# A change to a kernel

A Trainium2 kernel in raw Bass. Each change is traced through the code before it is run; then its result is given, and at the end why.

## The inputs

From the reference program:

~~~python
kernel_name = 'mk_recurrent_d1_jaxref_r8_af526f'
_drawn_inputs = setup_inputs
def setup_inputs(seed: int=0):
    np.random.seed(seed)
    _w = jnp.asarray
    def _L0_attn_setup():
        import jax, jax.numpy as jnp
        import numpy as np
        B_SZ, T, D_MODEL, N_STATE = (4, 512, 128, 32)
        D_FF = (int(8 / 3 * D_MODEL) + 7) // 8 * 8
        EPS = 1e-06
        def _rmsnorm(x, w):
            rms = jnp.sqrt(jnp.mean(x * x, axis=-1, keepdims=True) + EPS)
            return x / rms * w
        key = jax.random.key(seed)
        ks = jax.random.split(key, 8)
        return {'x': jax.random.normal(ks[0], (B_SZ, T, D_MODEL), dtype=jnp.float32), 'log_lambda': jax.random.normal(ks[1], (N_STATE,), dtype=jnp.float32) * 0.5 + 3.0, 'B_w': jax.random.normal(ks[2], (N_STATE, D_MODEL), dtype=jnp.float32) / np.sqrt(D_MODEL), 'C_w': jax.random.normal(ks[3], (D_MODEL, N_STATE), dtype=jnp.float32) / np.sqrt(N_STATE), 'D_skip': jnp.zeros((D_MODEL,), dtype=jnp.float32), 'ssm_norm_w': jnp.ones((D_MODEL,), dtype=jnp.float32), 'ffn_norm_w': jnp.ones((D_MODEL,), dtype=jnp.float32), 'w1': jax.random.normal(ks[4], (D_FF, D_MODEL), dtype=jnp.float32) / np.sqrt(D_MODEL), 'w2': jax.random.normal(ks[5], (D_MODEL, D_FF), dtype=jnp.float32) / np.sqrt(D_FF), 'w3': jax.random.normal(ks[6], (D_FF, D_MODEL), dtype=jnp.float32) / np.sqrt(D_MODEL)}
    _L0_attn_in = _L0_attn_setup()
    def _L0_ffn_setup():
        import jax, jax.numpy as jnp
        import numpy as np
        E = 8
        D = 128
        H = 256
        TOP_K = 2
        key = jax.random.key(seed)
        k_x, k_g, k_w1, k_w2 = jax.random.split(key, 4)
        B, S = (4, 256)
        inp = {'input': jax.random.normal(k_x, (B, S, D), dtype=jnp.float32), 'Wg': jax.random.normal(k_g, (D, E), dtype=jnp.float32) * 0.02, 'W1': jax.random.normal(k_w1, (E, D, H), dtype=jnp.float32) * 0.02, 'b1': jnp.zeros((E, H), dtype=jnp.float32), 'W2': jax.random.normal(k_w2, (E, H, D), dtype=jnp.float32) * 0.02, 'b2': jnp.zeros((E, D), dtype=jnp.float32)}
        return inp
    _L0_ffn_in = _L0_ffn_setup()
    _d = {'L0_attn_x': _L0_attn_in['x'], 'L0_attn_log_lambda': _L0_attn_in['log_lambda'], 'L0_attn_B_w': _L0_attn_in['B_w'], 'L0_attn_C_w': _L0_attn_in['C_w'], 'L0_attn_D_skip': _L0_attn_in['D_skip'], 'L0_attn_ssm_norm_w': _L0_attn_in['ssm_norm_w'], 'L0_attn_ffn_norm_w': _L0_attn_in['ffn_norm_w'], 'L0_attn_w1': _L0_attn_in['w1'], 'L0_attn_w2': _L0_attn_in['w2'], 'L0_attn_w3': _L0_attn_in['w3'], 'L0_ffn_Wg': _L0_ffn_in['Wg'], 'L0_ffn_W1': _L0_ffn_in['W1'], 'L0_ffn_b1': _L0_ffn_in['b1'], 'L0_ffn_W2': _L0_ffn_in['W2'], 'L0_ffn_b2': _L0_ffn_in['b2']}
    _x0 = _d['L0_attn_x']
    _d['L0_attn_x'] = jax.random.normal(jax.random.fold_in(jax.random.key(seed), 1), (16, 512, 128), dtype=_x0.dtype)
    del _x0
    return _d
def setup_inputs(seed=0):
    import zlib
    import numpy as np
    out = dict(_drawn_inputs(seed))
    spreads = {'L0_attn_D_skip': (0.0, 0.8),
     'L0_attn_ssm_norm_w': (1.0, 0.6),
     'L0_attn_ffn_norm_w': (1.0, 0.6),
     'L0_ffn_b1': (0.0, 0.313),
     'L0_ffn_b2': (0.0, 0.1)}
    factors = {}
    for name, (base, spread) in spreads.items():
        noise = np.random.default_rng([zlib.crc32(name.encode()), seed]).standard_normal(out[name].shape)
        drawn = base * np.exp(spread * noise) if base else spread * noise
        out[name] = jnp.asarray(drawn.astype(out[name].dtype))
    for name, factor in factors.items():
        out[name] = (out[name] * factor).astype(out[name].dtype)
    return out
~~~

## The kernel

This version passes the check below. Parts that the changes do not touch are left out, as marked.

~~~python
from collections import namedtuple
from contextlib import ExitStack
import concourse.bass as bass
from concourse import mybir
P = 128
D = 128
B = 16
T = 512
TT = T // P
NS = 32
FF = 344
FC = (FF + P - 1) // P
E = 8
# ... lines 14 to 18 left out
AHEAD = 3
FIRST = AHEAD + 1
STEPS = 6
LN_EPS = 1e-5
RMS_EPS = 1e-6
# ... lines 24 to 28 left out
Group = namedtuple("Group", "n half parity")
def after(g):
    return Group(g.n + 1, g.half + g.parity, 1 - g.parity)
def hidden_rows(s):
    return P if s < ES else min(P, FF - (s - ES) // 2 * P)
def build(nc, x, log_lambda, B_w, C_w, D_skip, ssm_norm_w, ffn_norm_w, w1, w2, w3, Wg, W1, b1, W2, b2, out):
    x_v = x.rearrange("b (j p) d -> b p j d", p=P)
    out_v = out.rearrange("b (j p) d -> b p j d", p=P)
    with ExitStack() as ctx:
        def sb(name, shape, dt=F32):
            return ctx.enter_context(nc.sbuf_tensor(name, shape, dt))
        def psum(name, shape):
            return ctx.enter_context(nc.psum_tensor(name, shape, F32))
        def sem(name):
            return ctx.enter_context(nc.semaphore(name))
        W1_raw = sb("W1_raw", [P, E, H])
        W1_row0 = sb("W1_row0", [P, E, H])
        W2_raw = sb("W2_raw", [P, E, HC, D])
        Wg_raw = sb("Wg_raw", [P, E])
        Wg_row0 = sb("Wg_row0", [P, E])
        w1_raw = sb("w1_raw", [P, FC, D])
        w3_raw = sb("w3_raw", [P, FC, D])
        w2_raw = sb("w2_raw", [P, FF])
        Bw_raw = sb("Bw_raw", [NS, D])
        Cw_raw = sb("Cw_raw", [D, NS])
        vec_rows = sb("vec_rows", [E + 3, D])
# ... lines 55 to 61 stand in the diff
        w13T_lo = [sb("w1T_lo", [P, FF], F32R), sb("w3T_lo", [P, FF], F32R)]
        w2T = sb("w2T", [P, FC, D])
        w2T_hi, w2T_lo = sb("w2T_hi", [P, FC, D], F32R), sb("w2T_lo", [P, FC, D], F32R)
        BT = sb("BT", [P, P])
        BT_hi, BT_lo = sb("BT_hi", [P, P], F32R), sb("BT_lo", [P, P], F32R)
        CT = sb("CT", [NS, D])
        C_stack = sb("C_stack", [3 * NS, D], F32R)
        vecT = sb("vecT", [P, E + 3])
        D_w = sb("D_w", [P, 1])
        lam_tanh, lam = sb("lam_tanh", [NS, 1]), sb("lam", [NS, 1])
# ... lines 72 to 81 stand in the diff
        rstd2, msq, msq_eps, rrms = sb("rstd2", [P, TT]), sb("msq", [P, TT]), sb("msq_eps", [P, TT]), sb("rrms", [P, TT])
        xn_tok, u_tok = sb("xn_tok", [P, TT, D]), sb("u_tok", [P, TT, D])
        xn_hi = [sb(f"xn_hi{i}", [P, T], F32R) for i in range(2)]
        xn_lo = [sb(f"xn_lo{i}", [P, T], F32R) for i in range(2)]
        u_hi, u_lo = sb("u_hi", [P, T], F32R), sb("u_lo", [P, T], F32R)
        du, base = sb("du", [P, T]), sb("base", [P, T])
        logits = sb("logits", [P, TT, E])
        top, top_i = sb("top", [P, TT, 8]), sb("top_i", [P, TT, 8], U32)
        gap, gap_tanh = sb("gap", [P, TT]), sb("gap_tanh", [P, TT])
        score = [sb(f"score{k}", [P, TT]) for k in range(2)]
        chosen = [sb(f"chosen{k}", [P, TT, E]) for k in range(2)]
        part = [sb(f"part{k}", [P, TT, E]) for k in range(2)]
        s_tok = sb("s_tok", [P, TT, E])
        s_row = sb("s_row", [E, T])
        s_b = [sb(f"s_b{i}", [P, T]) for i in range(4)]
        hs = sb("hs", [NS, T])
        hs_stack = sb("hs_stack", [3 * NS, T], F32R)
        x1 = [sb(f"x1_{i}", [P, T]) for i in range(2)]
        x1_sq = sb("x1_sq", [P, T])
        z_msq, z_r = sb("z_msq", [P, TT]), sb("z_r", [P, TT])
        r_row, r_b = sb("r_row", [1, T]), sb("r_b", [P, T])
# ... lines 103 to 112 left out
        m0, m1 = psum("m0", [P, T]), psum("m1", [P, T])
        x_loaded = [sem("x_even_loaded"), sem("x_odd_loaded")]
        small_loaded, ffn_loaded = sem("small_loaded"), sem("ffn_loaded")
        W1_loaded, b1_loaded, W2_loaded = sem("W1_loaded"), sem("b1_loaded"), sem("W2_loaded")
        stored = sem("stored")
        pool_consts, dve_consts, ident_made = sem("pool_consts"), sem("dve_consts"), sem("ident_made")
        lam_done, wt_t = sem("lam_done"), sem("wt_t")
        small_wt, small_hi, small_lo = sem("small_wt"), sem("small_hi"), sem("small_lo")
        ffn_wt, ffn_hi, ffn_lo = sem("ffn_wt"), sem("ffn_hi"), sem("ffn_lo")
# ... lines 122 to 128 stand in the diff
        xn_hi_done, du_done = sem("xn_hi_done"), sem("du_done")
        xn_lo_done, u_lo_done, base_done = sem("xn_lo_done"), sem("u_lo_done"), sem("base_done")
        bias_row = sem("bias_row")
        logits_mm, bu_mm, s_t = sem("logits_mm"), sem("bu_mm"), sem("s_t")
        route_step, gap_done, s_tok_done = sem("route_step"), sem("gap_done"), sem("s_tok_done")
        tanh_done, s_row_done = sem("tanh_done"), sem("s_row_done")
        s_b_done = [sem(f"s_b{i}_done") for i in range(4)]
        hs_done, hs_lo_done, hs_hi_done = sem("hs_done"), sem("hs_lo_done"), sem("hs_hi_done")
        c_mm, x1_done, sq_done, ms_mm = sem("c_mm"), sem("x1_done"), sem("sq_done"), sem("ms_mm")
        z_msq_done, z_r_done, r_t, r_row_done = sem("z_msq_done"), sem("z_r_done"), sem("r_t"), sem("r_row_done")
        r_b_done, z_done, z_hi_done, z_lo_done = sem("r_b_done"), sem("z_done"), sem("z_hi_done"), sem("z_lo_done")
        hid_mm, y_mm = sem("hid_mm"), sem("y_mm")
        h_hi_done, h_lo_done = sem("h_hi_done"), sem("h_lo_done")
        gate_done, gv_done, gv_hi_done, gv_lo_done = sem("gate_done"), sem("gv_done"), sem("gv_hi_done"), sem("gv_lo_done")
        y_scaled, moe_added = sem("y_scaled"), sem("moe_added")
        moe_silu_done, s_sum_done, sg_done, sg_t, out_done = sem("moe_silu_done"), sem("s_sum_done"), sem("sg_done"), sem("sg_t"), sem("out_done")
        def bank(g, s):
            return (g.parity * SLOTS + s) % 4
        def y_bank(g, k):
            return (g.parity * YS + k) % 2
# ... lines 149 to 157 left out
        def time_slots(g, last):
            for c in range(FIRST, SLOTS):
                yield g, c
            if not last:
                for c in range(FIRST):
                    yield after(g), c
        def ahead(g, c, by, last):
            if c + by < SLOTS:
                return g, c + by
            return None if last else (after(g), c + by - SLOTS)
        block = ctx.enter_context(nc.Block())
        @block.sync
        def _(sp):
            def load(g):
                passed(sp, x_loaded[g.parity], g.half * 16)
                sp.dma_start(x_all[:, bass.ds(g.n, 1), :, :].rearrange("p o j d -> p (o j) d"),
                             x_v[bass.ds(g.n, 1)].rearrange("o p j d -> p (o j) d")).then_inc(x_loaded[g.parity], 16)
# ... lines 175 to 179 left out
            def broadcast_r(g):
                sp.wait_ge(r_row_done, g.n + 1)
                sp.dma_start(r_b[:], r_row[:].unsqueeze(1).to_broadcast([1, P, T])).then_inc(r_b_done, 16)
            def store(g):
                sp.wait_ge(out_done, g.n + 1)
                sp.dma_start(out_v[bass.ds(g.n, 1)].rearrange("o p j d -> p (o j) d"),
                             x_all[:, bass.ds(g.n, 1), :, :].rearrange("p o j d -> p (o j) d")).then_inc(stored, 16)
            g0 = Group(0, 0, 0)
            load(g0)
            load(after(g0))
            sp.wait_ge(W1_shift, 1)
# ... lines 191 to 198 stand in the diff
                    broadcast_score(after(g), (c - 19) // 2)
            for c in range(FIRST):
                slot(g0, c, False)
            def step(g, last):
                if not isinstance(g.n, int):
# ... lines 204 to 211 stand in the diff
        @block.gpsimd
        def _(pool):
            nc.gpsimd.memset(ident[:], 0.0).then_inc(ident_made, 1)
            pool.wait_ge(ident_made, 1)
            nc.gpsimd.affine_select(out=ident[:], in_=ident[:], compare_op=ALU.not_equal, fill=1.0, base=0,
                                    pattern=[[-1, P]], channel_multiplier=1).then_inc(ident_made, 1)
            nc.gpsimd.memset(minus_half[:], -0.5)
            nc.gpsimd.memset(ones[:], 1.0).then_inc(pool_consts, 1)
            pool.wait_ge(pool_consts, 1)
            def rstd_pow(g):
                pool.wait_ge(var_done, g.n + 1)
                nc.gpsimd.tensor_tensor(rstd[:], var_eps[:], minus_half[:], ALU.pow).then_inc(rstd_done, 1)
            def rrms_pow(g):
                pool.wait_ge(msq_done, g.n + 1)
                nc.gpsimd.tensor_tensor(rrms[:], msq_eps[:], minus_half[:], ALU.pow).then_inc(rrms_done, 1)
            def bias_rows(g):
                pool.wait_ge(pool_consts, 1)
                pool.wait_ge(xn_lo_done, g.n + 1)
                nc.gpsimd.memset(xn_hi[g.parity][0:1, :].bitcast(F32), 1.0)
                nc.gpsimd.memset(xn_lo[g.parity][0:1, :].bitcast(F32), 0.0).then_inc(bias_row, 1)
            def add_expert(g, e):
                if e >= 2:
# ... lines 234 to 242 stand in the diff
            g0 = Group(0, 0, 0)
# ... lines 244 to 271 stand in the diff
            act.dma_start(Wg_raw[:], Wg).then_inc(small_loaded, 16)
            act.dma_start(Wg_row0[:], Wg[0:1, :].to_broadcast([P, E])).then_inc(small_loaded, 16)
            act.dma_start(Bw_raw[:], B_w).then_inc(small_loaded, 16)
            act.dma_start(Cw_raw[:], C_w).then_inc(small_loaded, 16)
            act.dma_start(vec_rows[0:E, :], b2).then_inc(small_loaded, 16)
# ... lines 277 to 279 left out
            act.dma_start(W1_raw[:], W1.rearrange("e d h -> d e h")).then_inc(W1_loaded, 16)
            act.dma_start(W1_row0[:], W1[:, 0:1, :].rearrange("e d h -> d e h").to_broadcast([P, E, H])).then_inc(W1_loaded, 16)
            act.dma_start(W2_raw[:], W2.rearrange("e (c p) d -> p e c d", p=P)).then_inc(W2_loaded, 16)
            full = FF // P * P
            for w, raw in ((w1, w1_raw), (w3, w3_raw)):
# ... lines 285 to 293 stand in the diff
            def xn_high(g):
                act.wait_ge(xn_t, g.n + 1)
                nc.scalar.activation(xn_hi[g.parity][:], m0[:], ACT.Copy).then_inc(xn_hi_done, 1)
            def u_high(g):
                act.wait_ge(u_t, g.n + 1)
                nc.scalar.activation(u_hi[:], m1[:], ACT.Copy)
                nc.scalar.activation(du[:], m1[:], ACT.Copy, scale=D_w[:, 0:1]).then_inc(du_done, 1)
            def gap_to_tanh(g):
                act.wait_ge(gap_done, g.n + 1)
                nc.scalar.activation(gap_tanh[:], gap[:], ACT.Tanh, scale=0.5).then_inc(tanh_done, 1)
            def hs_high(g):
                act.wait_ge(hs_done, g.n + 1)
                nc.scalar.activation(hs_stack[0:NS, :], hs[:], ACT.Copy)
                nc.scalar.activation(hs_stack[2 * NS:3 * NS, :], hs[:], ACT.Copy).then_inc(hs_hi_done, 1)
            def score_rows(g):
# ... lines 309 to 311 left out
                nc.scalar.activation(s_row[:], m0[0:E, :], ACT.Copy).then_inc(s_row_done, 1)
            def square(g):
                act.wait_ge(x1_done, g.n + 1)
                nc.scalar.activation(x1_sq[:], x1[g.parity][:], ACT.Square).then_inc(sq_done, 1)
            def r_rows(g):
                act.wait_ge(r_t, g.n + 1)
                nc.scalar.activation(r_row[:], m0[0:1, :], ACT.Copy).then_inc(r_row_done, 1)
            def z_high(g):
                act.wait_ge(z_done, g.n + 1)
                nc.scalar.activation(z_hi[:], z[:], ACT.Copy).then_inc(z_hi_done, 1)
            def evacuate(g, s):
# ... lines 323 to 327 left out
                elif s % 2 == 0:
                    act.wait_ge(hid_mm, g.n * SLOTS + s + 1)
                    nc.scalar.activation(gate[0:k, :], hid[b][0:k, :], ACT.Silu).then_inc(gate_done, 1)
                else:
                    act.wait_ge(gv_done, g.n * FC + f + 1)
                    nc.scalar.activation(h_hi[b][0:k, :], gv[f % 2][0:k, :], ACT.Copy).then_inc(gv_hi_done, 1)
            def moe_gate(g):
# ... lines 335 to 346 stand in the diff
            u_high(g0)
            act.wait_ge(b1_loaded, 16)
            nc.scalar.activation(W1_hi[:], W1_raw[:], ACT.Copy).then_inc(W1_hi_done, 1)
            hs_high(g0)
            gap_to_tanh(g0)
            act.wait_ge(W2_loaded, 16)
            nc.scalar.activation(W2_hi[:], W2_raw[:], ACT.Copy).then_inc(W2_hi_done, 1)
            score_rows(g0)
# ... lines 355 to 362 stand in the diff
            for c in range(FC):
                k = hidden_rows(ES + 2 * c)
                last = nc.scalar.activation(w2T_hi[0:k, c, :], w2T[0:k, c, :], ACT.Copy)
            last.then_inc(ffn_hi, 1)
            def slot(g, c, last):
                n = after(g) if c >= FIRST else g
# ... lines 369 to 399 stand in the diff
            for e in range(E):
                nc.vector.memset(expert_no[:, :, e:e + 1], float(e))
            nc.vector.memset(BT[:], 0.0)
            nc.vector.memset(lam_b[:], 1.0)
            nc.vector.memset(C_stack[:].bitcast(F32), 0.0).then_inc(dve_consts, 1)
            dve.wait_ge(dve_consts, 1)
            def statistics(g):
                dve.wait_ge(dve_consts, 1)
                dve.wait_ge(x_loaded[g.parity], g.half * 16 + 16)
                for j in range(TT):
                    last = nc.vector.bn_stats(bn[:, j, :], x_all[:, bass.ds(g.n, 1), j, :].rearrange("p o d -> p (o d)"))
# ... lines 411 to 413 left out
                nc.vector.tensor_tensor(mean_sum[:], half[1], half[4], ALU.add)
                nc.vector.tensor_tensor(mean_gap[:], half[1], half[4], ALU.subtract)
                nc.vector.tensor_tensor(square_sum[:], half[2], half[5], ALU.add).then_inc(stats_step, 1)
                dve.wait_ge(stats_step, g.n * STEPS + 2)
                nc.vector.tensor_scalar(mean[:], mean_sum[:], 0.5, None, ALU.mult)
                nc.vector.scalar_tensor_tensor(gap_square[:], mean_gap[:], 0.25, mean_gap[:], ALU.mult,
                                               ALU.mult).then_inc(stats_step, 1)
                dve.wait_ge(stats_step, g.n * STEPS + 3)
                nc.vector.scalar_tensor_tensor(var[:], square_sum[:], 1.0 / D, gap_square[:], ALU.mult,
                                               ALU.add).then_inc(stats_step, 1)
                dve.wait_ge(stats_step, g.n * STEPS + 4)
# ... lines 425 to 441 stand in the diff
                                        ALU.subtract).then_inc(xn_lo_done, 1)
            def u_low(g):
                dve.wait_ge(du_done, g.n + 1)
# ... lines 445 to 453 stand in the diff
                nc.vector.tensor_tensor_scan(hs[:], lam_b[:], m1[0:NS, :], 0.0, ALU.mult, ALU.add).then_inc(hs_done, 1)
            def route_top(g):
                for j in range(TT):
                    last = nc.vector.max(top[:, j, :], logits[:, j, :])
                last.then_inc(route_step, 1)
                dve.wait_ge(route_step, g.n * 6 + 2)
                nc.vector.tensor_tensor(gap[:], top[:, :, 0], top[:, :, 1], ALU.subtract).then_inc(gap_done, 1)
                for j in range(TT):
                    last = nc.vector.max_index(top_i[:, j, :], top[:, j, :], logits[:, j, :])
                last.then_inc(route_step, 1)
                dve.wait_ge(route_step, g.n * 6 + 3)
                for k in range(2):
                    last = nc.vector.tensor_tensor(chosen[k][:], top_i[:, :, k:k + 1].to_broadcast([P, TT, E]),
                                                   expert_no[:], ALU.is_equal)
                last.then_inc(route_step, 1)
            def route_scores(g):
                dve.wait_ge(tanh_done, g.n + 1)
                for k, sign in enumerate((0.5, -0.5)):
                    last = nc.vector.tensor_scalar(score[k][:], gap_tanh[:], sign, 0.5, ALU.mult, ALU.add)
                last.then_inc(route_step, 1)
                dve.wait_ge(route_step, g.n * 6 + 5)
                for k in range(2):
                    last = nc.vector.tensor_tensor(part[k][:], chosen[k][:],
                                                   score[k][:].unsqueeze(2).to_broadcast([P, TT, E]), ALU.mult)
# ... lines 478 to 496 stand in the diff
                if s < ES:
                    dve.wait_ge(h_hi_done, g.n * ES + s + 1)
                    nc.vector.scalar_tensor_tensor(h_lo[b][:], hid[b][:], 0.0, h_hi[b][:].bitcast(F32),
                                                   ALU.max, ALU.subtract).then_inc(h_lo_done, 1)
                elif s % 2:
                    dve.wait_ge(gv_hi_done, g.n * FC + f + 1)
                    nc.vector.tensor_tensor(h_lo[b][0:k, :], gv[f % 2][0:k, :], h_hi[b][0:k, :].bitcast(F32),
                                            ALU.subtract).then_inc(gv_lo_done, 1)
            def gate_value(g, s):
# ... lines 506 to 509 left out
                nc.vector.tensor_tensor(gv[f % 2][0:k, :], hid[b][0:k, :], gate[0:k, :], ALU.mult).then_inc(gv_done, 1)
            def scale_expert(g, e):
# ... lines 512 to 517 left out
                nc.vector.scalar_tensor_tensor((ys[e % 2] if e else moe)[:], y[y_bank(g, e)][:], vecT[:, e:e + 1],
                                               s_b[e % 4][:], ALU.add, ALU.mult).then_inc(y_scaled, 1)
            def second_residual(g):
                dve.wait_ge(y_mm, g.n * YS + YS)
                nc.vector.tensor_tensor(s_sum[:], y[y_bank(g, E)][:], x1[g.parity][:], ALU.add).then_inc(s_sum_done, 1)
            def gated(g):
                dve.wait_ge(moe_silu_done, g.n + 1)
                dve.wait_ge(s_sum_done, g.n + 1)
                nc.vector.tensor_tensor(sg[:], s_sum[:], moe_silu[:], ALU.mult).then_inc(sg_done, 1)
            def result(g):
                dve.wait_ge(sg_t, g.n + 1)
                xg = x_all[:, bass.ds(g.n, 1), :, :].rearrange("p o j d -> p (o j d)")
                nc.vector.tensor_tensor(xg, m1[:], xg, ALU.add).then_inc(out_done, 1)
# ... lines 531 to 537 stand in the diff
            nc.vector.tensor_scalar(lam_b[:], lam_b[:], lam[:, 0:1], None, ALU.mult).then_inc(lam_done, 1)
            dve.wait_ge(wt_t, 1)
            nc.vector.tensor_copy(vecT[:], hid[0][:, 0:E + 3]).then_inc(small_wt, 1)
            dve.wait_ge(small_wt, 1)
            dve.wait_ge(small_loaded, 16 * 8)
            nc.vector.tensor_tensor(Wg_raw[:], Wg_raw[:], Wg_row0[:], ALU.subtract)
            nc.vector.tensor_tensor(D_w[:], vecT[:, E:E + 1], vecT[:, E + 1:E + 2], ALU.mult).then_inc(small_wt, 1)
            nc.vector.tensor_scalar(BT[:, 0:NS], hid[1][:, 0:NS], vecT[:, E + 1:E + 2], None, ALU.mult)
# ... lines 546 to 552 stand in the diff
            u_low(g0)
# ... lines 554 to 564 stand in the diff
            z_mean_square(g0)
            low_part(g0, 0)
# ... lines 567 to 573 stand in the diff
            last.then_inc(ffn_wt, 1)
            for c in range(FC):
                k = hidden_rows(ES + 2 * c)
                last = nc.vector.tensor_copy(w2T[0:k, c, :], hid[3][0:k, c * D:c * D + D])
            last.then_inc(ffn_wt, 2)
            dve.wait_ge(ffn_hi, 1)
            for i in range(2):
                nc.vector.tensor_tensor(w13T_lo[i][:], w13T[i][:], w13T_hi[i][:].bitcast(F32), ALU.subtract)
            for c in range(FC):
                k = hidden_rows(ES + 2 * c)
                last = nc.vector.tensor_tensor(w2T_lo[0:k, c, :], w2T[0:k, c, :], w2T_hi[0:k, c, :].bitcast(F32),
                                               ALU.subtract)
            last.then_inc(ffn_lo, 1)
            def slot(g, c, last):
                n = after(g) if c >= FIRST else g
                nxt = ahead(g, c, 1, last)
                if nxt and nxt[1] >= ES:
                    low_part(*nxt)
                nxt = ahead(g, c, 2, last)
                if nxt and nxt[1] < ES:
                    low_part(*nxt)
                elif nxt and nxt[1] % 2:
                    gate_value(*nxt)
                if c % 2 == 0 and 2 <= c < ES + 2:
                    scale_expert(g, (c - 2) // 2)
# ... lines 599 to 625 stand in the diff
                for gg, c in time_slots(g, last):
                    slot(gg, c, last)
                    if c == 0:
                        second_residual(g)
# ... lines 630 to 636 stand in the diff
                    second_residual(g)
                    gated(g)
                    result(g)
            iterations(dve, step)
        @block.tensor
        def _(pe):
            def three(out_ap, w_hi, w_lo, v_hi, v_lo, start=True, stop=True):
                pe.matmul(out_ap, w_hi, v_hi, start=start, stop=False)
                pe.matmul(out_ap, w_hi, v_lo, start=False, stop=False)
                return pe.matmul(out_ap, w_lo, v_hi, start=False, stop=stop)
            def xn_transpose(g):
                pe.wait_ge(xn_tok_done, g.n + 1)
                for j in range(TT):
                    last = pe.transpose(m0[:, j * P:(j + 1) * P], xn_tok[:, j, :], ident[:])
                last.then_inc(xn_t, 1)
            def u_transpose(g):
                pe.wait_ge(u_tok_done, g.n + 1)
                for j in range(TT):
                    last = pe.transpose(m1[:, j * P:(j + 1) * P], u_tok[:, j, :], ident[:])
                last.then_inc(u_t, 1)
            def router(g):
                pe.wait_ge(base_done, g.n + 1)
# ... lines 659 to 666 stand in the diff
                three(m1[:], BT_hi[:], BT_lo[:], u_hi[:], u_lo[:]).then_inc(bu_mm, 1)
            def score_transpose(g):
                pe.wait_ge(s_tok_done, g.n + 1)
                for j in range(TT):
                    last = pe.transpose(m0[0:E, j * P:(j + 1) * P], s_tok[:, j, :], ident[:])
                last.then_inc(s_t, 1)
            def state_output(g):
                pe.wait_ge(s_row_done, g.n + 1)
                pe.wait_ge(hs_lo_done, g.n + 1)
                pe.matmul(m0[:], C_stack[:], hs_stack[:], start=True, stop=True).then_inc(c_mm, 1)
# ... lines 677 to 683 stand in the diff
                for j in range(TT):
                    last = pe.transpose(m0[0:1, j * P:(j + 1) * P], z_r[:, j:j + 1], ident[:])
                last.then_inc(r_t, 1)
            def result_transpose(g):
                pe.wait_ge(sg_done, g.n + 1)
                for j in range(TT):
                    last = pe.transpose(m1[:, j * P:(j + 1) * P], sg[:, j * P:(j + 1) * P], ident[:])
                last.then_inc(sg_t, 1)
            def first_product(g, s):
                k, b = hidden_rows(s), bank(g, s)
                if s < ES:
# ... lines 695 to 699 left out
                    cols = slice(c * P, (c + 1) * P)
                    last = three(hid[b][:], W1_hi[:, e, cols], W1_lo[:, e, cols], xn_hi[g.parity][:], xn_lo[g.parity][:])
                else:
# ... lines 703 to 707 left out
                    cols = slice(f * P, f * P + k)
                    last = three(hid[b][0:k, :], w13T_hi[i][:, cols], w13T_lo[i][:, cols], z_hi[:], z_lo[:])
                last.then_inc(hid_mm, 1)
            def second_product(g, s):
                k, b = hidden_rows(s), bank(g, s)
                if s < ES:
# ... lines 714 to 720 left out
                    last = three(y[y_bank(g, e)][:], W2_hi[:, e, c, :], W2_lo[:, e, c, :], h_hi[b][:], h_lo[b][:],
# ... lines 722 to 724 left out
                elif s % 2:
# ... lines 726 to 729 left out
                    last = three(y[y_bank(g, E)][:], w2T_hi[0:k, f, :], w2T_lo[0:k, f, :], h_hi[b][0:k, :], h_lo[b][0:k, :],
# ... lines 731 to 737 left out
            pe.transpose(hid[1][:, 0:NS], Bw_raw[:], ident[0:NS, 0:NS])
            pe.transpose(hid[2][0:NS, 0:D], Cw_raw[:], ident[:]).then_inc(wt_t, 1)
# ... lines 740 to 746 left out
            for c in range(FC):
                k = hidden_rows(ES + 2 * c)
                last = pe.transpose(hid[3][0:k, c * D:c * D + D], w2_raw[:, c * P:c * P + k], ident[:])
            last.then_inc(wt_t, 1)
            pe.wait_ge(small_lo, 1)
            router(g0)
            state_input(g0)
            score_transpose(g0)
            state_output(g0)
            z_sums(g0)
# ... lines 757 to 763 stand in the diff
            def slot(g, c, last):
                n = after(g) if c >= FIRST else g
                nxt = ahead(g, c, AHEAD, last)
# ... lines 767 to 794 stand in the diff
                    result_transpose(g)
            iterations(pe, step)
_INS = ['L0_attn_x', 'L0_attn_log_lambda', 'L0_attn_B_w', 'L0_attn_C_w', 'L0_attn_D_skip', 'L0_attn_ssm_norm_w',
        'L0_attn_ffn_norm_w', 'L0_attn_w1', 'L0_attn_w2', 'L0_attn_w3', 'L0_ffn_Wg', 'L0_ffn_W1', 'L0_ffn_b1',
        'L0_ffn_W2', 'L0_ffn_b2']
_OUTS = [((B, T, D), 'float32')]
# ... lines 801 to 818 left out
~~~

## The check

Each version is built for the chip and then run in the instruction-level simulator with its race detector on. The run must end, and the outputs must be finite and agree with the reference within bounds. A version can fail by a data race, a semaphore race, a deadlock, NaN or inf, wrong values, a read of memory that it has not written, or a refusal by the build. The simulator fills memory that was never written with NaN and refuses most reads of bytes that still belong to an earlier tile.

## Change 1, to the kernel above

~~~diff
--- before.py
+++ after.py
@@ -55,7 +55,7 @@
         log_lam = sb("log_lam", [NS, 1])
         W1_hi, W1_lo = sb("W1_hi", [P, E, H], F32R), sb("W1_lo", [P, E, H], F32R)
         W2_hi, W2_lo = sb("W2_hi", [P, E, HC, D], F32R), sb("W2_lo", [P, E, HC, D], F32R)
-        Wg_hi, Wg_lo = sb("Wg_hi", [P, E], F32R), sb("Wg_lo", [P, E], F32R)
+        Wg_parts = sb("Wg_parts", [P, 2, E], F32R)
         w1T, w3T = sb("w1T", [P, FF]), sb("w3T", [P, FF])
         w13T = [w1T, w3T]
         w13T_hi = [sb("w1T_hi", [P, FF], F32R), sb("w3T_hi", [P, FF], F32R)]
@@ -72,10 +72,12 @@
         lam_b = sb("lam_b", [NS, T])
         ident = sb("ident", [P, P])
         ones = sb("ones", [P, 1])
+        warm = sb("warm", [P, 1])
         minus_half = sb("minus_half", [P, TT])
         expert_no = sb("expert_no", [P, TT, E])
         x_all = sb("x_all", [P, B, TT, D])
         bn = sb("bn", [P, TT, 6])
+        shift = sb("shift", [P, TT])
         mean_sum, mean_gap, square_sum = sb("mean_sum", [P, TT]), sb("mean_gap", [P, TT]), sb("square_sum", [P, TT])
         mean, gap_square, var = sb("mean", [P, TT]), sb("gap_square", [P, TT]), sb("var", [P, TT])
         var_eps, rstd = sb("var_eps", [P, TT]), sb("rstd", [P, TT])
@@ -122,7 +124,7 @@
         W1_shift, W1_hi_done, W1_lo_done = sem("W1_shift"), sem("W1_hi_done"), sem("W1_lo_done")
         W2_hi_done, W2_lo_done = sem("W2_hi_done"), sem("W2_lo_done")
         stats_step = sem("stats_step")
-        var_done, msq_done = sem("var_done"), sem("msq_done")
+        var_done, shift_done, msq_done = sem("var_done"), sem("shift_done"), sem("msq_done")
         rstd_done, rrms_done = sem("rstd_done"), sem("rrms_done")
         xn_tok_done, u_tok_done = sem("xn_tok_done"), sem("u_tok_done")
         xn_t, u_t = sem("xn_t"), sem("u_t")
@@ -191,8 +193,9 @@
             sp.dma_start(W1_raw[0:1], b1.rearrange("(o e) h -> o e h", o=1)).then_inc(b1_loaded, 16)
             broadcast_score(g0, 0)
             broadcast_score(g0, 1)
-            broadcast_r(g0)
             def slot(g, c, last):
+                if c == 5:
+                    broadcast_r(g)
                 if c % 2 and c + 3 < ES:
                     broadcast_score(g, (c + 3) // 2)
                 if c in (19, 21) and not last:
@@ -204,8 +207,6 @@
                     load(after(after(g)))
                 for gg, c in time_slots(g, last):
                     slot(gg, c, last)
-                    if c == 1:
-                        broadcast_r(gg)
                 store(g)
             iterations(sp, step)
             sp.wait_ge(stored, B * 16)
@@ -234,9 +235,16 @@
                     pool.wait_ge(moe_added, g.n * (E - 1) + e - 1)
                 pool.wait_ge(y_scaled, g.n * E + e + 1)
                 nc.gpsimd.tensor_tensor(moe[:], moe[:], ys[e % 2][:], ALU.add).then_inc(moe_added, 1)
+            def hs_low(g):
+                pool.wait_ge(hs_hi_done, g.n + 1)
+                nc.gpsimd.tensor_tensor(hs_stack[NS:2 * NS, :], hs[:], hs_stack[0:NS, :].bitcast(F32),
+                                        ALU.subtract).then_inc(hs_lo_done, 1)
             def z_pow(g):
                 pool.wait_ge(z_msq_done, g.n + 1)
                 nc.gpsimd.tensor_tensor(z_r[:], z_msq[:], minus_half[:], ALU.pow).then_inc(z_r_done, 1)
+            def z_scale(g):
+                pool.wait_ge(r_b_done, g.n * 16 + 16)
+                nc.gpsimd.tensor_tensor(z[:], x1[g.parity][:], r_b[:], ALU.mult).then_inc(z_done, 1)
             def z_low(g):
                 pool.wait_ge(z_hi_done, g.n + 1)
                 nc.gpsimd.tensor_tensor(z_lo[:], z[:], z_hi[:].bitcast(F32), ALU.subtract).then_inc(z_lo_done, 1)
@@ -244,28 +252,30 @@
             rstd_pow(g0)
             rrms_pow(g0)
             bias_rows(g0)
+            hs_low(g0)
             z_pow(g0)
-            z_low(g0)
             def slot(g, c, last):
-                n = after(g) if c >= FIRST else g
                 if c % 2 and 5 <= c < ES + 2:
                     add_expert(g, (c - 3) // 2)
-                if not last:
-                    if c == 4:
+                if c == 7:
+                    z_scale(g)
+                if c == 9:
+                    z_low(g)
+                if c >= FIRST and not last:
+                    n = after(g)
+                    if c == 5:
                         rstd_pow(n)
-                    if c == 5:
+                    if c == 7:
                         rrms_pow(n)
-                    if c == 9:
+                    if c == 12:
                         bias_rows(n)
-                    if c == 20:
-                        z_pow(n)
-            for c in range(FIRST):
-                slot(g0, c, False)
+                    if c == 17:
+                        hs_low(n)
             def step(g, last):
                 for gg, c in time_slots(g, last):
                     slot(gg, c, last)
-                    if c == 3:
-                        z_low(gg)
+                    if c == 2:
+                        z_pow(gg)
             iterations(pool, step)
         @block.scalar
         def _(act):
@@ -285,9 +295,17 @@
                 act.dma_start(raw[:, 0:FF // P, :], w[0:full, :].rearrange("(c p) d -> p c d", p=P)).then_inc(ffn_loaded, 16)
                 act.dma_start(raw[0:FF - full, FC - 1, :], w[full:FF, :]).then_inc(ffn_loaded, 16)
             act.dma_start(w2_raw[:], w2).then_inc(ffn_loaded, 16)
+            def xn_tokens(g):
+                act.wait_ge(pool_consts, 1)
+                act.wait_ge(shift_done, g.n + 1)
+                for j in range(TT):
+                    last = nc.scalar.activation(
+                        xn_tok[:, j, :], x_all[:, bass.ds(g.n, 1), j, :].rearrange("p o d -> p (o d)"),
+                        ACT.Identity, bias=shift[:, j:j + 1], scale=rstd[:, j:j + 1])
+                last.then_inc(xn_tok_done, 1)
             def u_tokens(g):
+                act.wait_ge(xn_tok_done, g.n + 1)
                 act.wait_ge(rrms_done, g.n + 1)
-                act.wait_ge(xn_tok_done, g.n + 1)
                 for j in range(TT):
                     last = nc.scalar.activation(u_tok[:, j, :], xn_tok[:, j, :], ACT.Copy, scale=rrms[:, j:j + 1])
                 last.then_inc(u_tok_done, 1)
@@ -335,12 +353,15 @@
                 act.wait_ge(moe_added, g.n * (E - 1) + E - 1)
                 nc.scalar.activation(moe_silu[:], moe[:], ACT.Silu).then_inc(moe_silu_done, 1)
             g0 = Group(0, 0, 0)
+            act.wait_ge(pool_consts, 1)
+            nc.scalar.activation(warm[:], ones[:], ACT.Silu)
             act.wait_ge(lam_done, 16)
             nc.scalar.activation(lam_tanh[:], log_lam[:], ACT.Tanh, scale=0.5).then_inc(lam_done, 1)
+            xn_tokens(g0)
             u_tokens(g0)
             xn_high(g0)
             act.wait_ge(small_wt, 3)
-            nc.scalar.activation(Wg_hi[:], Wg_raw[:], ACT.Copy)
+            nc.scalar.activation(Wg_parts[:, 0, :], Wg_raw[:], ACT.Copy)
             nc.scalar.activation(BT_hi[:], BT[:], ACT.Copy)
             nc.scalar.activation(C_stack[0:NS, :], CT[:], ACT.Copy)
             nc.scalar.activation(C_stack[NS:2 * NS, :], CT[:], ACT.Copy).then_inc(small_hi, 1)
@@ -355,8 +376,6 @@
             square(g0)
             evacuate(g0, 0)
             evacuate(g0, 1)
-            r_rows(g0)
-            z_high(g0)
             act.wait_ge(ffn_wt, 3)
             for i in range(2):
                 nc.scalar.activation(w13T_hi[i][:], w13T[i][:], ACT.Copy)
@@ -369,31 +388,33 @@
                 nxt = ahead(g, c, 2, last)
                 if nxt:
                     evacuate(*nxt)
+                if c == 5:
+                    r_rows(g)
+                if c == 9:
+                    z_high(g)
                 if c == 18:
                     moe_gate(g)
                 if c >= FIRST and not last:
-                    if c == 6:
+                    if c == 7:
+                        xn_tokens(n)
+                    if c == 8:
                         u_tokens(n)
-                    if c == 8:
+                    if c == 10:
                         xn_high(n)
-                    if c == 9:
+                    if c == 11:
                         u_high(n)
-                    if c == 13:
+                    if c == 16:
                         hs_high(n)
                         gap_to_tanh(n)
-                    if c == 15:
+                    if c == 19:
                         score_rows(n)
-                    if c == 18:
-                        square(n)
             for c in range(FIRST):
                 slot(g0, c, False)
             def step(g, last):
                 for gg, c in time_slots(g, last):
                     slot(gg, c, last)
-                    if c == 1:
-                        r_rows(gg)
-                    if c == 3:
-                        z_high(gg)
+                    if c == 0:
+                        square(gg)
             iterations(act, step)
         @block.vector
         def _(dve):
@@ -425,17 +446,12 @@
                 nc.vector.tensor_scalar(var_eps[:], var[:], LN_EPS, None, ALU.add).then_inc(var_done, 1)
             def mean_square(g):
                 dve.wait_ge(rstd_done, g.n + 1)
+                nc.vector.scalar_tensor_tensor(shift[:], mean[:], -1.0, rstd[:], ALU.mult, ALU.mult).then_inc(shift_done, 1)
                 nc.vector.tensor_tensor(rstd2[:], rstd[:], rstd[:], ALU.mult).then_inc(stats_step, 1)
                 dve.wait_ge(stats_step, g.n * STEPS + 5)
                 nc.vector.tensor_tensor(msq[:], rstd2[:], var[:], ALU.mult).then_inc(stats_step, 1)
                 dve.wait_ge(stats_step, g.n * STEPS + 6)
                 nc.vector.tensor_scalar(msq_eps[:], msq[:], RMS_EPS, None, ALU.add).then_inc(msq_done, 1)
-            def xn_tokens(g):
-                for j in range(TT):
-                    last = nc.vector.tensor_scalar(
-                        xn_tok[:, j, :], x_all[:, bass.ds(g.n, 1), j, :].rearrange("p o d -> p (o d)"),
-                        mean[:, j:j + 1], rstd[:, j:j + 1], ALU.subtract, ALU.mult)
-                last.then_inc(xn_tok_done, 1)
             def xn_low(g):
                 dve.wait_ge(xn_hi_done, g.n + 1)
                 nc.vector.tensor_tensor(xn_lo[g.parity][:], m0[:], xn_hi[g.parity][:].bitcast(F32),
@@ -445,9 +461,10 @@
                 nc.vector.tensor_tensor(u_lo[:], m1[:], u_hi[:].bitcast(F32), ALU.subtract).then_inc(u_lo_done, 1)
             def skip_sum(g):
                 nc.vector.tensor_tensor(base[:], m0[:], du[:], ALU.add).then_inc(base_done, 1)
-            def route_copy(g):
+            def route_sum(g):
                 dve.wait_ge(logits_mm, g.n + 1)
-                nc.vector.tensor_copy(logits[:].rearrange("p j e -> p (j e)"), m0[:, 0:TT * E]).then_inc(route_step, 1)
+                nc.vector.tensor_reduce(logits[:], m0[:, 0:2 * TT * E].rearrange("p (j i e) -> p j e i", j=TT, i=2),
+                                        mybir.AxisListType.X, ALU.add).then_inc(route_step, 1)
             def scan(g):
                 dve.wait_ge(bu_mm, g.n + 1)
                 dve.wait_ge(route_step, g.n * 6 + 1)
@@ -478,19 +495,12 @@
                 last.then_inc(route_step, 1)
                 dve.wait_ge(route_step, g.n * 6 + 6)
                 nc.vector.tensor_tensor(s_tok[:], part[0][:], part[1][:], ALU.add).then_inc(s_tok_done, 1)
-            def hs_low(g):
-                dve.wait_ge(hs_hi_done, g.n + 1)
-                nc.vector.tensor_tensor(hs_stack[NS:2 * NS, :], hs[:], hs_stack[0:NS, :].bitcast(F32),
-                                        ALU.subtract).then_inc(hs_lo_done, 1)
             def first_residual(g):
                 dve.wait_ge(c_mm, g.n + 1)
                 nc.vector.tensor_tensor(x1[g.parity][:], m0[:], base[:], ALU.add).then_inc(x1_done, 1)
             def z_mean_square(g):
                 dve.wait_ge(ms_mm, g.n + 1)
-                nc.vector.tensor_scalar(z_msq[:], m1[:, 0:TT], 1.0 / D, RMS_EPS, ALU.mult, ALU.add).then_inc(z_msq_done, 1)
-            def z_scale(g):
-                dve.wait_ge(r_b_done, g.n * 16 + 16)
-                nc.vector.tensor_tensor(z[:], x1[g.parity][:], r_b[:], ALU.mult).then_inc(z_done, 1)
+                nc.vector.tensor_scalar(z_msq[:], m0[:, 0:TT], 1.0 / D, RMS_EPS, ALU.mult, ALU.add).then_inc(z_msq_done, 1)
             def low_part(g, s):
                 k, b = hidden_rows(s), bank(g, s)
                 f = (s - ES) // 2
@@ -531,7 +541,6 @@
             g0 = Group(0, 0, 0)
             statistics(g0)
             mean_square(g0)
-            xn_tokens(g0)
             dve.wait_ge(lam_done, 17)
             nc.vector.tensor_scalar(lam[:], lam_tanh[:], 0.5, 0.5, ALU.mult, ALU.add).then_inc(lam_done, 1)
             dve.wait_ge(lam_done, 18)
@@ -546,7 +555,7 @@
             nc.vector.tensor_copy(CT[:], hid[2][0:NS, 0:D]).then_inc(small_wt, 1)
             xn_low(g0)
             dve.wait_ge(small_hi, 1)
-            nc.vector.tensor_tensor(Wg_lo[:], Wg_raw[:], Wg_hi[:].bitcast(F32), ALU.subtract)
+            nc.vector.tensor_tensor(Wg_parts[:, 1, :], Wg_raw[:], Wg_parts[:, 0, :].bitcast(F32), ALU.subtract)
             nc.vector.tensor_tensor(BT_lo[:], BT[:], BT_hi[:].bitcast(F32), ALU.subtract)
             nc.vector.tensor_tensor(C_stack[2 * NS:3 * NS, :], CT[:], C_stack[0:NS, :].bitcast(F32),
                                     ALU.subtract).then_inc(small_lo, 1)
@@ -554,11 +563,10 @@
             skip_sum(g0)
             dve.wait_ge(W1_loaded, 32)
             nc.vector.tensor_tensor(W1_raw[:], W1_raw[:], W1_row0[:], ALU.subtract).then_inc(W1_shift, 1)
-            route_copy(g0)
+            route_sum(g0)
             scan(g0)
             route_top(g0)
             route_scores(g0)
-            hs_low(g0)
             dve.wait_ge(W1_hi_done, 1)
             nc.vector.tensor_tensor(W1_lo[:], W1_raw[:], W1_hi[:].bitcast(F32), ALU.subtract).then_inc(W1_lo_done, 1)
             first_residual(g0)
@@ -567,7 +575,6 @@
             low_part(g0, 1)
             dve.wait_ge(W2_hi_done, 1)
             nc.vector.tensor_tensor(W2_lo[:], W2_raw[:], W2_hi[:].bitcast(F32), ALU.subtract).then_inc(W2_lo_done, 1)
-            z_scale(g0)
             dve.wait_ge(wt_t, 2)
             for i in range(2):
                 last = nc.vector.tensor_scalar(w13T[i][:], (y[0], y[1])[i][:, 0:FF], vecT[:, E + 2:E + 3], None, ALU.mult)
@@ -599,27 +606,21 @@
                 if c >= FIRST and not last:
                     if c == 4:
                         statistics(n)
-                    if c == 5:
+                    if c == 6:
                         mean_square(n)
-                        xn_tokens(n)
-                    if c == 8:
+                    if c == 11:
                         xn_low(n)
-                    if c == 9:
+                    if c == 12:
                         u_low(n)
                         skip_sum(n)
-                    if c == 11:
-                        route_copy(n)
-                    if c == 12:
+                    if c == 15:
+                        route_sum(n)
                         scan(n)
                         route_top(n)
-                    if c == 13:
+                    if c == 17:
                         route_scores(n)
-                    if c == 14:
-                        hs_low(n)
-                    if c == 17:
+                    if c == 21:
                         first_residual(n)
-                    if c == 20:
-                        z_mean_square(n)
             for c in range(FIRST):
                 slot(g0, c, False)
             def step(g, last):
@@ -630,7 +631,7 @@
                     if c == 1:
                         gated(g)
                     if c == 2:
-                        z_scale(gg)
+                        z_mean_square(gg)
                     if c == 3:
                         result(g)
                 if last:
@@ -659,8 +660,10 @@
                 pe.wait_ge(bias_row, g.n + 1)
                 for j in range(TT):
                     cols = slice(j * P, (j + 1) * P)
-                    last = three(m0[:, j * E:(j + 1) * E], xn_hi[g.parity][:, cols], xn_lo[g.parity][:, cols],
-                                 Wg_hi[:], Wg_lo[:])
+                    products = m0[:, 2 * j * E:2 * (j + 1) * E]
+                    parts = Wg_parts[:].rearrange("p i e -> p (i e)")
+                    pe.matmul(products, xn_hi[g.parity][:, cols], parts, start=True, stop=False)
+                    last = pe.matmul(products, xn_lo[g.parity][:, cols], parts, start=False, stop=True)
                 last.then_inc(logits_mm, 1)
             def state_input(g):
                 pe.wait_ge(u_lo_done, g.n + 1)
@@ -677,7 +680,7 @@
             def z_sums(g):
                 pe.wait_ge(sq_done, g.n + 1)
                 for j in range(TT):
-                    last = pe.matmul(m1[:, j:j + 1], x1_sq[:, j * P:(j + 1) * P], ones[:, 0:1], start=True, stop=True)
+                    last = pe.matmul(m0[:, j:j + 1], x1_sq[:, j * P:(j + 1) * P], ones[:, 0:1], start=True, stop=True)
                 last.then_inc(ms_mm, 1)
             def r_transpose(g):
                 pe.wait_ge(z_r_done, g.n + 1)
@@ -757,7 +760,6 @@
             pe.wait_ge(W1_lo_done, 1)
             first_product(g0, 0)
             first_product(g0, 1)
-            r_transpose(g0)
             first_product(g0, 2)
             pe.wait_ge(W2_lo_done, 1)
             pe.wait_ge(ffn_lo, 1)
@@ -767,28 +769,28 @@
                 if nxt:
                     first_product(*nxt)
                 second_product(g, c)
+                if c == 4:
+                    r_transpose(g)
                 if c >= FIRST and not last:
-                    if c == 7:
+                    if c == 9:
                         xn_transpose(n)
-                    if c == 8:
+                    if c == 10:
                         u_transpose(n)
-                    if c == 10:
-                        router(n)
-                    if c == 11:
+                    if c == 13:
                         state_input(n)
                     if c == 14:
+                        router(n)
+                    if c == 18:
                         score_transpose(n)
-                    if c == 16:
+                    if c == 20:
                         state_output(n)
-                    if c == 19:
-                        z_sums(n)
             for c in range(FIRST):
                 slot(g0, c, False)
             def step(g, last):
                 for gg, c in time_slots(g, last):
                     slot(gg, c, last)
-                    if c == 0:
-                        r_transpose(gg)
+                    if c == 1:
+                        z_sums(gg)
                     if c == 2:
                         result_transpose(g)
                 if last:
~~~

### Trace

1. Hunks in order.
- `Wg_hi`, `Wg_lo` become `Wg_parts` [P, 2, E]; new `warm`, `shift`, semaphore `shift_done`.
- SP: `broadcast_r` moves to slot 5 of its own group.
- Pool: gains `hs_low` and `z_scale`; new slots rstd_pow 5, rrms_pow 7, z_scale 7, z_low 9, bias_rows 12, hs_low 17, z_pow at wrapped c == 2; the prologue slot loop goes.
- ACT: gains `xn_tokens` and a warm Silu; r_rows 5, xn_tokens 7, u_tokens 8, z_high 9, xn_high 10, u_high 11, hs_high and gap_to_tanh 16, score_rows 19, square at wrapped 0.
- DVE: writes `shift`; `route_sum` replaces `route_copy`; `z_mean_square` reads m0; slots mean_square 6, xn_low 11, u_low and skip_sum 12, route_sum, scan, route_top 15, route_scores 17, first_residual 21, z_mean_square at wrapped 2.
- PE: router is two matmuls per j; `z_sums` writes m0; slots r_transpose 4, xn_transpose 9, u_transpose 10, state_input 13, router 14, score_transpose 18, state_output 20, z_sums at wrapped 1.

2. Constants. FC = 3, FIRST = 4. ES and SLOTS are left out; `19` and `21` as the last broadcast slots and `s < ES` with (e, c) fit ES = 16, SLOTS = 22. A step runs c = 4..21 of g, then c = 0..3 of after(g) unless last. Each moved function runs once per group: prologue for g0 (hs_low, z_pow, square, z_sums, z_mean_square), own-group slots 4 to 9 for r_transpose through z_low. The `g.n + 1` counts hold. The dropped Pool prologue slots 0..3 now contain nothing.

3. m0 users for group n, in order: xn_transpose (PE 9), xn_high, xn_low, skip_sum, router (waits `base_done`), route_sum (waits `logits_mm`), score_transpose (waits `s_tok_done`, after the `route_step` waits), score_rows, state_output (waits `s_row_done`), first_residual (`c_mm`), z_sums (`sq_done`, after `x1_done`), z_mean_square (`ms_mm`), r_transpose (`z_r_done`, after `z_msq_done`), r_rows (`r_t`). Is the next xn_transpose ordered after the r_rows read? It waits `xn_tok_done`, raised by ACT at slot 7. A stronger chain: z_scale waits `r_b_done`, behind `r_row_done`; but on Pool, slot 7 z_scale precedes rrms_pow, not xn_tokens. PE slot 9 also follows second_product of slots 8 and 9, which wait on ACT work issued after slot 5 (waits left out). ACT's queue is strict FIFO, and r_rows precedes xn_tokens there, so the m0 read is behind the `xn_tok_done` increment.

4. m1. state_input (PE 13) waits `u_lo_done`, after `du_done`, so both readers of u are finished. scan waits `bu_mm`. result_transpose(g) at wrapped 2 follows state_output(n), which waits `hs_lo_done`, after `hs_hi_done`, after `hs_done`. u_transpose(n) at 10 against result(g-1) at DVE wrapped 3: `u_tok_done` follows `rrms_done`, `msq_done`, and mean_square at DVE slot 6, with `stats_step` waits after result. Ordered.

5. Router values. Products per j occupy columns 16j..16j+15, total 64, as [i, e]. (xn_hi + xn_lo) times [Wg_hi | Wg_lo] accumulates; `start=True` of j+1 clears only bits, after group j has stopped. `"p (j i e) -> p j e i"` reduces i innermost into logits [P, TT, E]. One PSUM input on DVE, legal. `Wg_parts[:, 0]` is written by ACT before `small_hi`, `[:, 1]` by DVE after `small_hi` and before `small_lo`, which PE waits on.

6. `shift`. It is -mean·rstd, after `rstd_done`; `mean` was written before the `stats_step` +3 wait. Identity gives x·rstd - mean·rstd, equal to the old form. ACT's reads of `rstd` and `x_all` are behind `shift_done`. Overwrites: rstd_pow(n+1) waits `var_done`, from DVE slot 4 of the next step, after xn_low(n), which is behind `xn_hi_done`, `xn_t`, `xn_tok_done`. xn_tok and u_tok are rewritten a whole step after their transposes. `warm` reads `ones` after `pool_consts`; it is never read.

7. Deadlock question, slots 4 to 12. DVE 4 statistics; Pool 5 add_expert(1) needs y_scaled of e = 1 (DVE 4), then rstd_pow. DVE 6: scale_expert(2), then mean_square waits `rstd_done` (Pool 5). Pool 7: add_expert(2), z_scale waits SP slot 5. SP slot 5: broadcast_r waits r_rows (ACT 5), which waits r_transpose (PE 4), which waits z_pow (Pool wrapped 2), z_mean_square (DVE 2), z_sums (PE 1), square (ACT 0), first_residual (DVE 21). All point backwards. broadcast_score(g, 4) now sits behind broadcast_r in slot 5; its consumer is DVE slot 10. ACT 7 xn_tokens waits DVE 6. ACT 8 waits Pool 7, which needs only DVE 6 and ACT 5. ACT 9 z_high waits Pool 7; Pool 9 z_low waits ACT 9. PE 9 waits ACT 7, ACT 10 xn_high waits PE 9, ACT 11 waits PE 10. DVE 11 and 12 wait ACT 10 and 11. ACT 10's evacuate(12) needs first_product(12) from PE 9. No cycle.

8. Slots 13 to 21. PE 13 first_product(16) needs z, done at 9. PE 13 waits DVE 12; PE 14 waits DVE 12 and Pool 12. DVE 15 waits PE 14. ACT 16 waits DVE 15, which needs evacuate(17) work: `gate_value(17)` at DVE 15 needs gate of 16 (ACT 14). Pool 17: add_expert(7) needs DVE 16, then hs_low needs ACT 16. DVE 17 waits ACT 16. ACT 18 moe_gate waits Pool 17. PE 18 waits DVE 17, ACT 19 waits PE 18, PE 20 waits ACT 19 and Pool 17, DVE 21 waits PE 20, SP 19 and 21 broadcast from `s_row` after ACT 19 (their waits are left out). Consumers scale_expert(n, 0) come at wrapped 2. Backward edges only.

9. `s_row` overwrite at ACT 19: the last broadcast of g is at SP 11, and the waits of score_rows are left out; the write moved later, from 15.

10. Single buffers z, r_b. z_scale(n) writes z after z_low(g) on Pool, chained through `z_lo_done`, PE, and back via `r_t`. z_hi and z_lo are rewritten at slot 9 of the next step, after r_transpose, which follows the PE products of slots 16..21. r_b is rewritten after r_rows(n), behind z_pow(n), which follows z_scale(g) via the z chain. x1 is parity-buffered. bias_rows at 12 waits `xn_lo_done`; skip_sum reads m0, not xn_hi.

11. Pool `hs_low`. Operands all SBUF, both inputs start at partition 0, output at partition 32, dtype F32R. The Trainium skill's GPSIMD Engine Reference says each Q7 core owns 16 partitions for ordinary compute, so can a Pool `tensor_tensor` read partitions 0..31 and write 32..63, rounded to F32R? Pool `z_low` already writes F32R `z_lo`, which settles the dtype in this kernel. On a shifted output partition the Trainium skill does not say that the build refuses it. This stays open. `hs` reads: behind `hs_hi_done`; the next scan is behind PE work after `hs_lo_done`.

12. Weighing. No certain fault follows from the printed lines. The riskiest new accesses are the m0 reuse, closed by `pe.wait_ge(xn_tok_done, g.n + 1)` with r_rows earlier on ACT and by `pe.wait_ge(z_r_done, g.n + 1)`, and the partition-shifted Pool write, which could be refused. The version is expected to pass.

Verdict before the run: it passes the check (chance of passing: 66 in 100).

### Result

The version failed with a data race.

~~~text
RaceCondition: Serialization hazard (Pool instruction with Q7 core 2 writing SBUF partitions 32-47 then Pool instruction with Q7 core 0 writing SBUF partitions 32-47): the earlier instruction is Pool instruction #28 and engine Pool is only synchronized with Pool instructions through #27 when the current instruction issues; two Q7 cores both reading, or both writing, the same 16 SBUF partitions at the same time can corrupt data and hang the Pool engine (seen on trn2 hardware). Make the Pool engine wait for the earlier instruction's completion before it issues the current one.
Earlier instruction:
I-332 :  PL TensorTensor wait:S[y_scaled]>=R[Pool_tmp_329] out=[dt.float32@moe_set:[[512, 128], [1, 512]]] in=[dt.float32@moe_set:[[512, 128], [1, 512]], dt.float32@ys1_set:[[512, 128], [1, 512]]] op=AluOpType.add  update:S[moe_added]++1
Current instruction:
I-334 :  PL TensorTensor wait:S[hs_hi_done]>=R[Pool_tmp_269] out=[dt.float32r@hs_stack_set+16384:[[512, 32], [1, 512]]] in=[dt.float32@hs_set:[[512, 32], [1, 512]], dt.float32@hs_stack_set:[[512, 32], [1, 512]]] op=AluOpType.subtract  update:S[hs_lo_done]++1
~~~

## Trying a fix

The message names I-332, Pool instruction #28, the `moe` add, then I-334, the subtraction into `hs_stack` at offset 16384. Pool slot 17 issues `add_expert(g, 7)` and then `hs_low(n)`. Cores count from the operand's start partition, so the add's core 2 writes partitions 32-47, while the subtraction, starting at partition 32, writes them with core 0. `hs_low` waits only for `hs_hi_done`, which does not cover that add; synchronization reaches #27. The change's move of `hs_low` to Pool set this off. A repair can wait for all seven adds of g, `moe_added` at `g.n * (E - 1) + E - 1`. The wait belongs in slot 17, since the prologue has no add. The next Pool instruction, `z_pow`, already follows `hs_lo_done` through `c_mm`, `x1_done`, `sq_done`, `ms_mm` and `z_msq_done`. Other printed Pool operands start at partition 0.

~~~diff
--- before.py
+++ after.py
@@ -271,4 +271,5 @@
                         bias_rows(n)
                     if c == 17:
+                        pool.wait_ge(moe_added, g.n * (E - 1) + E - 1)
                         hs_low(n)
             def step(g, last):
~~~

The added wait counts exactly the seven increments issued per group before it, so Pool is synchronized through #28 when the subtraction issues. It depends only on earlier Pool work, hence it adds no deadlock, and the next increment of `moe_added` comes later on Pool. Prologue `hs_low(g0)` follows the earlier Pool work through `bias_row` and `logits_mm`. The remaining risk is a second fault, such as one in the unprinted waits, that this race hid. Chance of passing: 82 in 100.

The patched version passed the check.

The run confirms that one wait on `moe_added` in slot 17 ends the race and that no second fault shows in this check; the patched version was not run on a chip. The patch cures the fault: `hs_low` now issues only after `add_expert(g, 7)` completes. It gives up the overlap of these two Pool instructions and keeps every part of the change.

## Why change 1 failed

The deciding rule comes from the message: two Q7 cores may not both read, or both write, the same 16 partitions at once, even in different tensors. The Trainium skill's GPSIMD Engine Reference adds that consecutive Pool instructions do not hold the cores in step. Before the change `hs_low` ran on DVE, at slot 14, where no Q7 core made the shifted write. The message reports corruption and hangs seen on trn2; a chip was not run.

The trace in hindsight. Step 11 reached the instruction and asked whether Pool can "read partitions 0..31 and write 32..63", but treated that only as a question of build refusal and ended "This stays open". The build accepted it. The step assumed that a legal instruction with ordered operands is safe, and it cited the GPSIMD page without applying that page's warning on consecutive Pool instructions. Read as a fixed map of cores to partitions, its premise is false: the cores are counted from the operand's start partition.

Step 8 named the pair, "Pool 17: add_expert(7) needs DVE 16, then hs_low needs ACT 16", but tested it only for deadlock and never asked what separates the two on Pool.

Step 12's "No certain fault follows from the printed lines" was therefore false. Step 8's "which needs evacuate(17) work" is also wrong: `gate_value(17)` at DVE 15 needs evacuate(16) of ACT 14, while evacuate(17) at ACT 15 waits on `gv_done` from that same `gate_value(17)`. No cycle comes of it. The m0 reuse that step 12 ranked as risky stands unchanged in the patched version, which passed.

To carry over. When an instruction moves to GpSimd and one of its operands starts at another partition than the operands of other Pool instructions, list the Pool instructions that may still run beside it. Check that waits order the later one behind the earlier one's completion wherever two of them both read, or both write, the same partitions from different cores, even in different tensors.
